# First batch's stack fill moved to direct SBUF-to-SBUF loads, with the second stack's clear moved to the Pool engine

A Trainium2 kernel in raw Bass, reviewed for correctness before it was run.

## The reference

~~~python
import numpy as np
import jax
import jax.numpy as jnp
def _softmax(x, axis=-1):
    return jax.nn.softmax(x, axis=axis)
def _gelu(x):
    return jax.nn.gelu(x, approximate=True)
def _silu(x):
    return jax.nn.silu(x)
def _sigmoid(x):
    return jax.nn.sigmoid(x)
def _layernorm(x, axis=-1, eps=1e-05):
    m = jnp.mean(x, axis=axis, keepdims=True)
    v = jnp.var(x, axis=axis, keepdims=True)
    return (x - m) / jnp.sqrt(v + eps)
def _scatter_add(tgt, idx, src, axis=0):
    return tgt.at[idx].add(src)
def _segment_sum(src, seg, n):
    return jax.ops.segment_sum(src, seg, n)
kernel_name = 'mk_adaln_d1_jaxref_r8_2bd802'
def setup_inputs(seed: int=0):
    np.random.seed(seed)
    _w = jnp.asarray
    def _L0_attn_setup():
        import jax, jax.numpy as jnp
        import numpy as np
        NUM_HEADS = 16
        LN_EPS = 1e-05
        FEAT_EPS = 0.0001
        key = jax.random.key(seed)
        ks = jax.random.split(key, 4)
        B, L, D = (2, 256, 128)
        scale = 0.02
        return {'x': jax.random.normal(ks[0], (B, L, D), dtype=jnp.float32), 'Wqkv': jax.random.normal(ks[1], (3 * D, D), dtype=jnp.float32) * scale, 'bqkv': jnp.zeros((3 * D,), dtype=jnp.float32), 'Wout': jax.random.normal(ks[2], (D, D), dtype=jnp.float32) * scale, 'bout': jnp.zeros((D,), dtype=jnp.float32), 'gamma': jnp.ones((D,), dtype=jnp.float32), 'beta': jnp.zeros((D,), dtype=jnp.float32)}
    _L0_attn_in = _L0_attn_setup()
    def _L0_ffn_setup():
        import jax, jax.numpy as jnp
        import numpy as np
        B, N, D, H, E = (4, 128, 128, 16, 8)
        DK = D // H
        HID = 4 * D
        EPS = 1e-05
        def _layernorm(x, w, b):
            m = jnp.mean(x, axis=-1, keepdims=True)
            v = jnp.mean(jnp.square(x - m), axis=-1, keepdims=True)
            return (x - m) * jax.lax.rsqrt(v + EPS) * w + b
        def _msa(x, w_qkv, w_proj):
            b, n, d = x.shape
            qkv = (x @ w_qkv).reshape(b, n, 3, H, DK)
            q = qkv[:, :, 0].transpose(0, 2, 1, 3)
            k = qkv[:, :, 1].transpose(0, 2, 1, 3)
            v = qkv[:, :, 2].transpose(0, 2, 1, 3)
            attn = jnp.einsum('bhnd,bhmd->bhnm', q, k) * (1.0 / np.sqrt(DK))
            attn = jax.nn.softmax(attn, axis=-1)
            y = jnp.einsum('bhnm,bhmd->bhnd', attn, v)
            y = y.transpose(0, 2, 1, 3).reshape(b, n, d)
            return y @ w_proj
        def _moe_mlp(x, gate_w, gate_b, w1, w2):
            b, n, d = x.shape
            xf = x.reshape(b * n, d)
            logits = xf @ gate_w + gate_b
            one_hot = jax.nn.one_hot(jnp.argmax(logits, axis=-1), E, dtype=xf.dtype)
            h = jax.nn.gelu(jnp.einsum('td,edh->teh', xf, w1), approximate=True)
            y = jnp.einsum('teh,ehd->ted', h, w2)
            out = jnp.einsum('te,ted->td', one_hot, y)
            return out.reshape(b, n, d)
        key = jax.random.key(seed)
        ks = jax.random.split(key, 8)
        s = 0.02
        return {'x': jax.random.normal(ks[0], (B, N, D), jnp.float32), 'ln1_w': jnp.ones((D,), jnp.float32), 'ln1_b': jnp.zeros((D,), jnp.float32), 'w_qkv': jax.random.normal(ks[1], (D, 3 * D), jnp.float32) * s, 'w_proj': jax.random.normal(ks[2], (D, D), jnp.float32) * s, 'ln2_w': jnp.ones((D,), jnp.float32), 'ln2_b': jnp.zeros((D,), jnp.float32), 'gate_w': jax.random.normal(ks[3], (D, E), jnp.float32) * s, 'gate_b': jnp.zeros((E,), jnp.float32), 'w1': jax.random.normal(ks[4], (E, D, HID), jnp.float32) * s, 'w2': jax.random.normal(ks[5], (E, HID, D), jnp.float32) * s}
    _L0_ffn_in = _L0_ffn_setup()
    _L0_c = _w((lambda *s: np.random.randn(*s).astype(np.float32) * 0.05)(8, 128))
    _L0_wmod = _w((lambda *s: np.random.randn(*s).astype(np.float32) * 0.05)(128, 6 * 128) * 128 ** (-0.5))
    _d = {'L0_attn_x': _L0_attn_in['x'], 'L0_attn_Wqkv': _L0_attn_in['Wqkv'], 'L0_attn_bqkv': _L0_attn_in['bqkv'], 'L0_attn_Wout': _L0_attn_in['Wout'], 'L0_attn_bout': _L0_attn_in['bout'], 'L0_attn_gamma': _L0_attn_in['gamma'], 'L0_attn_beta': _L0_attn_in['beta'], 'L0_ffn_ln1_w': _L0_ffn_in['ln1_w'], 'L0_ffn_ln1_b': _L0_ffn_in['ln1_b'], 'L0_ffn_w_qkv': _L0_ffn_in['w_qkv'], 'L0_ffn_w_proj': _L0_ffn_in['w_proj'], 'L0_ffn_ln2_w': _L0_ffn_in['ln2_w'], 'L0_ffn_ln2_b': _L0_ffn_in['ln2_b'], 'L0_ffn_gate_w': _L0_ffn_in['gate_w'], 'L0_ffn_gate_b': _L0_ffn_in['gate_b'], 'L0_ffn_w1': _L0_ffn_in['w1'], 'L0_ffn_w2': _L0_ffn_in['w2'], 'L0_c': _L0_c, 'L0_wmod': _L0_wmod}
    _x0 = _d['L0_attn_x']
    _d['L0_attn_x'] = jax.random.normal(jax.random.fold_in(jax.random.key(seed), 1), (8, 512, 128), dtype=_x0.dtype)
    del _x0
    return _d
def reference(L0_attn_x, L0_attn_Wqkv, L0_attn_bqkv, L0_attn_Wout, L0_attn_bout, L0_attn_gamma, L0_attn_beta, L0_ffn_ln1_w, L0_ffn_ln1_b, L0_ffn_w_qkv, L0_ffn_w_proj, L0_ffn_ln2_w, L0_ffn_ln2_b, L0_ffn_gate_w, L0_ffn_gate_b, L0_ffn_w1, L0_ffn_w2, L0_c, L0_wmod):
    def _L0_attn_ref(x, Wqkv, bqkv, Wout, bout, gamma, beta):
        import jax, jax.numpy as jnp
        import numpy as np
        NUM_HEADS = 16
        LN_EPS = 1e-05
        FEAT_EPS = 0.0001
        B, L, D = x.shape
        H = NUM_HEADS
        E = D // H
        qkv = x @ Wqkv.T + bqkv
        q, k, v = jnp.split(qkv, 3, axis=-1)
        q = q.reshape(B, L, H, E)
        k = k.reshape(B, L, H, E)
        v = v.reshape(B, L, H, E)
        q = (jax.nn.elu(q) + 1.0 + FEAT_EPS) / jnp.sqrt(jnp.asarray(E, q.dtype))
        k = jax.nn.elu(k) + 1.0 + FEAT_EPS
        kv = jnp.einsum('blhe,blhf->blhef', k, v)
        kv_cumsum = jnp.cumsum(kv, axis=1)
        k_cumsum = jnp.cumsum(k, axis=1)
        num = jnp.einsum('blhe,blhef->blhf', q, kv_cumsum)
        den = jnp.einsum('blhe,blhe->blh', q, k_cumsum)[..., None] + FEAT_EPS
        out = (num / den).reshape(B, L, D)
        out = out @ Wout.T + bout
        mu = jnp.mean(out, axis=-1, keepdims=True)
        var = jnp.var(out, axis=-1, keepdims=True)
        return (out - mu) / jnp.sqrt(var + LN_EPS) * gamma + beta
    def _L0_ffn_ref(x, ln1_w, ln1_b, w_qkv, w_proj, ln2_w, ln2_b, gate_w, gate_b, w1, w2):
        import jax, jax.numpy as jnp
        import numpy as np
        B, N, D, H, E = (4, 128, 128, 16, 8)
        DK = D // H
        HID = 4 * D
        EPS = 1e-05
        def _layernorm(x, w, b):
            m = jnp.mean(x, axis=-1, keepdims=True)
            v = jnp.mean(jnp.square(x - m), axis=-1, keepdims=True)
            return (x - m) * jax.lax.rsqrt(v + EPS) * w + b
        def _msa(x, w_qkv, w_proj):
            b, n, d = x.shape
            qkv = (x @ w_qkv).reshape(b, n, 3, H, DK)
            q = qkv[:, :, 0].transpose(0, 2, 1, 3)
            k = qkv[:, :, 1].transpose(0, 2, 1, 3)
            v = qkv[:, :, 2].transpose(0, 2, 1, 3)
            attn = jnp.einsum('bhnd,bhmd->bhnm', q, k) * (1.0 / np.sqrt(DK))
            attn = jax.nn.softmax(attn, axis=-1)
            y = jnp.einsum('bhnm,bhmd->bhnd', attn, v)
            y = y.transpose(0, 2, 1, 3).reshape(b, n, d)
            return y @ w_proj
        def _moe_mlp(x, gate_w, gate_b, w1, w2):
            b, n, d = x.shape
            xf = x.reshape(b * n, d)
            logits = xf @ gate_w + gate_b
            one_hot = jax.nn.one_hot(jnp.argmax(logits, axis=-1), E, dtype=xf.dtype)
            h = jax.nn.gelu(jnp.einsum('td,edh->teh', xf, w1), approximate=True)
            y = jnp.einsum('teh,ehd->ted', h, w2)
            out = jnp.einsum('te,ted->td', one_hot, y)
            return out.reshape(b, n, d)
        x = x + _msa(_layernorm(x, ln1_w, ln1_b), w_qkv, w_proj)
        x = x + _moe_mlp(_layernorm(x, ln2_w, ln2_b), gate_w, gate_b, w1, w2)
        return x
    x = L0_attn_x
    mod = (_silu(L0_c) @ L0_wmod).reshape(L0_c.shape[0], 6, 1, -1)
    sa, ca, ga, sb, cb, gb = (mod[:, 0], mod[:, 1], mod[:, 2], mod[:, 3], mod[:, 4], mod[:, 5])
    ga = (2 * (ga >= 0) - 1) * jnp.maximum(jnp.abs(ga), 0.25)
    gb = (2 * (gb >= 0) - 1) * jnp.maximum(jnp.abs(gb), 0.25)
    h = _layernorm(x, axis=-1) * (1 + ca) + sa
    x = x + ga * _L0_attn_ref(h, L0_attn_Wqkv, L0_attn_bqkv, L0_attn_Wout, L0_attn_bout, L0_attn_gamma, L0_attn_beta)
    h = _layernorm(x, axis=-1) * (1 + cb) + sb
    x = x + gb * _L0_ffn_ref(h, L0_ffn_ln1_w, L0_ffn_ln1_b, L0_ffn_w_qkv, L0_ffn_w_proj, L0_ffn_ln2_w, L0_ffn_ln2_b, L0_ffn_gate_w, L0_ffn_gate_b, L0_ffn_w1, L0_ffn_w2)
    return x
_drawn_inputs = setup_inputs
def setup_inputs(seed=0):
    import zlib
    import numpy as np
    out = dict(_drawn_inputs(seed))
    spreads = {'L0_attn_bqkv': (0.0, 0.1),
     'L0_attn_bout': (0.0, 0.1),
     'L0_attn_gamma': (1.0, 0.2),
     'L0_attn_beta': (0.0, 0.375),
     'L0_ffn_ln1_w': (1.0, 0.6),
     'L0_ffn_ln1_b': (0.0, 0.8),
     'L0_ffn_ln2_w': (1.0, 0.6),
     'L0_ffn_ln2_b': (0.0, 0.8),
     'L0_ffn_gate_b': (0.0, 0.691)}
    factors = {'L0_attn_Wqkv': 4.199,
     'L0_ffn_w_qkv': 8.0,
     'L0_ffn_w_proj': 8.0,
     'L0_ffn_gate_w': 4.675,
     'L0_ffn_w1': 4.294,
     'L0_ffn_w2': 4.208}
    for name, (base, spread) in spreads.items():
        noise = np.random.default_rng([zlib.crc32(name.encode()), seed]).standard_normal(out[name].shape)
        drawn = base * np.exp(spread * noise) if base else spread * noise
        out[name] = jnp.asarray(drawn.astype(out[name].dtype))
    for name, factor in factors.items():
        out[name] = (out[name] * factor).astype(out[name].dtype)
    return out
~~~

## The kernel before

This version passed the check below.

Parts that the change does not touch are left out, as marked.

~~~python
import concourse.bass as bass
from concourse import mybir
from contextlib import ExitStack
import math
F32 = mybir.dt.float32
BF16 = mybir.dt.bfloat16
I32 = mybir.dt.int32
U32 = mybir.dt.uint32
ALU = mybir.AluOpType
ACT = mybir.ActivationFunctionType
AX = mybir.AxisListType.X
P = 128
B = 8
L = 512
D = 128
H = 16
E = D // H
C = L // P
T = B * C
NE = 8
HID = 4 * D
HC = HID // P
MT = T + NE - 1
G = 4
GH = H // G
VW = 32
S = H // 2
PRODUCTS, KR = 8, 8 * E - 1
HALF = P // 2
LN_EPS = 1e-5
FEAT_EPS = 1e-4
NM = 6
HS = D + NE
LAG = 2
SLOTS = 10
ROW = 3 * D + 1
REGION = (T + 1) * P
R4, XIN = 4, 20
EARLY = B - 2
NA = C * EARLY - NE + 1
Q_PART = (0, 0, 0, 1, 1, 2)
K_PART = (0, 1, 2, 0, 1, 0)
LIN_HALF = [(p // GH) % 2 for p in range(H)]
LIN_SLOT = [GH * (p // (2 * GH)) + p % GH for p in range(H)]
SOFT_HALF = [(p % GH) // 2 for p in range(H)]
SOFT_SLOT = [2 * (p // GH) + p % 2 for p in range(H)]
C_ID = 0
C_CAUSAL = C_ID + P
C_HMASK = C_CAUSAL + P
C_BEFORE = C_HMASK + H
C_ONES = C_BEFORE + P
C_STARTS = C_ONES + P
C_INDEX = C_STARTS + MT
C_FIRST = C_INDEX + P
C_LEFT = C_FIRST + NE
C_ROW = C_LEFT + T
C_ALL = C_ROW + 1
class Buffers:
    pass
def adaln_kernel(nc, x, wqkv, bqkv, wout, bout, gamma, beta, ln1_w, ln1_b, w_qkv, w_proj,
# ... lines 61 to 68 left out
    with top:
        def sb(name, shape, dt=F32, ctx=top):
            return ctx.enter_context(nc.sbuf_tensor(name, shape, dt))
        k.bank = [top.enter_context(nc.psum_tensor(f"bank{i}", [P, 4 * P], F32)) for i in range(4)]
        k.pair = [top.enter_context(nc.psum_tensor(f"pair{i}", [P, 8 * P], F32)) for i in range(2)]
# ... lines 74 to 78 left out
        k.h_tiles = k.h_all[:].rearrange("p (t s) -> p t s", s=HS)
        k.qs = [sb(f"q_stack{i}", [P, S, L], BF16) for i in range(2)]
        k.ks = [sb(f"k_stack{i}", [P, S, L], BF16) for i in range(2)]
        k.vp = [sb(f"values{i}", [P, C, H, E + 1]) for i in range(2)]
        k.s_stk = [top.enter_context(nc.semaphore(f"stacks{i}")) for i in range(2)]
# ... lines 84 to 116 left out
        k.linear_dram = nc.dram_tensor("linear_parts", [B, 6, P, L], BF16).ap()
        k.softmax_dram = nc.dram_tensor("softmax_parts", [B, 6, P, L], BF16).ap()
        k.mod_dram = nc.dram_tensor("modulation", [5, B, D], F32).ap()
        k.rows_dram = nc.dram_tensor("token_rows", [NE * REGION, ROW], F32).ap()
# ... lines 121 to 128 left out
        k.s_w = top.enter_context(nc.semaphore("experts_weights_in"))
        k.s_rs = [top.enter_context(nc.semaphore(f"rows_stored{i}")) for i in range(SLOTS)]
        k.s_sc = top.enter_context(nc.semaphore("results_stored"))
        program(nc, k)
SILU, CT, QUERY, PROJECT, WO, SETUP = 3, 4, 7, 13, 16, 27
N_SMALL = 7 * 16
N_PROJECTION = 8 * 16
N_MODULATIONS = 2 * 16
def small_loads(nc, sp, k, sem):
# ... lines 138 to 146 left out
    with nc.allow_non_contiguous_dma("columns of gains and shifts"):
        for dst, src in loads:
            sp.dma_start(dst, src).then_inc(sem, 16)
    assert 16 * len(loads) == N_SMALL
def projection_loads(sp, k, sem):
# ... lines 152 to 154 left out
def modulation_loads(sp, k, sem):
# ... lines 156 to 158 left out
    sp.dma_start(k.gb_all[:].rearrange("p (o f) -> p o f", o=1),
                 k.mod_dram[4:5].rearrange("o b d -> o (b d)").unsqueeze(0).to_broadcast([P, 1, B * D])
                 ).then_inc(sem, 16)
def wait(eng, sem, value):
    if isinstance(value, int) and value <= 0:
        return
    eng.wait_ge(sem, value)
def store_parts(sp, dst, parts, stored):
    sp.dma_start(dst.rearrange("z p l -> p z l"), parts[:]).then_inc(stored, 16)
QUERY_PART, KEY_PART = (0, 0, 0, 1, 1, 2), (0, 1, 2, 0, 1, 0)
STACK_LOADS = [(side, i) for i in range(6) for side in range(2)]
N_STACK = len(STACK_LOADS) * 16
def load_stack(eng, k, dram, u, b, side, i, loaded):
    dst = (k.ks if side else k.qs)[u][i:P:PRODUCTS].rearrange("p s l -> p (s l)")
    part = 3 * side + (KEY_PART if side else QUERY_PART)[i]
    eng.dma_start(dst, dram[b, part].rearrange("(h s) l -> h (s l)", s=S)).then_inc(loaded, 16)
def carve(space):
    at = [0]
    names = "abcd"
    def piece(shape, dt=F32, parts=P):
        n = math.prod(shape) // (2 if dt is BF16 else 1)
        ap = space[0:parts, at[0]:at[0] + n]
        at[0] += n
        if dt is BF16:
            ap = ap.bitcast(BF16)
        axes = names[0:len(shape)]
        sizes = {axis: size for axis, size in zip(axes, shape)}
        return ap.rearrange("p (" + " ".join(axes) + ") -> p " + " ".join(axes), **sizes) if len(shape) > 1 else ap
    return piece
def program(nc, k):
    with ExitStack() as ctx, ExitStack() as early:
        def sem(name):
            return ctx.enter_context(nc.semaphore(name))
        def sem_early(name):
            return early.enter_context(nc.semaphore(name))
        qs, ks, vp, ones = k.qs, k.ks, k.vp, k.ones
        W = C * D
        NS = 2 * C
        NL = C * G // 2
# ... lines 198 to 201 left out
        a_ex, a_r1 = a([2, L]), a([2, L])
        a_parts = a([6, L], BF16)
        raw = carve(k.c_space)
        wl_raw, wo_raw, wo_pos, bv_raw = raw([3, D]), raw([D]), raw([D]), raw([D])
        ws_raw, wm, ct = raw([3 * D]), raw([NM * D]), raw([B])
        c_raw, c_exp, c_rec, c_silu = (raw([D], parts=B) for i in range(4))
        gamma_r, beta_r = raw([D], parts=B), raw([D], parts=B)
        sgn, mag, mrow = raw([2, D], parts=B), raw([2, D], parts=B), raw([5, D], parts=B)
        spad = [b([C - 1, H * VW]) for i in range(2)]
        nt = b([2, G * P])
# ... lines 212 to 242 left out
        w_s_mr, w_s_md, w_s_f = sem_early("modulation_rows"), sem_early("modulation_stored"), sem_early("filled")
        w_s_z = sem_early("stacks_cleared")
        w_s_o, w_s_sm, w_s_ml, w_s_pl = (sem_early("ones_stored"), sem_early("small_loads"),
                                         sem_early("modulations_in"), sem_early("projection_in"))
# ... lines 247 to 249 left out
        a_s_pj, a_s_ex, a_s_rl, a_s_ph = sem_early("a_projected"), sem_early("a_exp"), sem_early("a_relu"), sem_early("a_features")
        a_s_p1, a_s_r1, a_s_p2, a_s_p3 = sem_early("a_part1"), sem_early("a_rest1"), sem_early("a_part2"), sem_early("a_part3")
        a_s_v, a_s_vc, a_s_kt, a_s_kc = sem_early("a_v"), sem_early("a_v_copied"), sem_early("a_k_transposed"), sem_early("a_k_copied")
        a_s_ps = sem_early("a_parts_stored")
        s_init, s_pad, s_vp = sem_early("b_init"), sem_early("b_states_cleared"), sem_early("b_values")
        s_at, s_am, s_sm, s_sp = sem_early("b_products"), sem_early("b_masked"), sem_early("b_state"), sem_early("b_state_masked")
        s_nm, s_nt, s_tr = sem_early("b_numerators"), sem_early("b_numerators_out"), sem_early("b_turned")
        s_rc, s_on, s_ot, s_oc = sem_early("b_reciprocals"), sem_early("b_normalised"), sem_early("b_output_turned"), sem_early("b_output_copied")
# ... lines 258 to 277 left out
        def unit(g):
            return 0 <= g < B * NL
        def of(a, b):
            return a[:, b * W:(b + 1) * W]
# ... lines 282 to 289 left out
        def feature(b, z):
            return k.fq_all[:, b * L:(b + 1) * L] if z == 0 else a_fk[:]
        STEPS = range(-3, B + 1)
        d_s_vp = sem("d_values")
# ... lines 294 to 307 left out
        END = T - C
        LAST = END - C
# ... lines 310 to 313 left out
        NB = B * G
        USES = 5
        SCALE = E ** -0.5
# ... lines 317 to 320 left out
        def score_bank(s):
            t = s - (NB - 2) * 16
            return b_s[s % len(b_s)] if t < 0 else b_t[t % len(b_t)]
        def early_bank(m):
            return ring[m % 2 if m < 16 else m % len(ring)]
        def row_slot(f):
            i = (f + 6) % SLOTS
            return rows_low[:, i] if i < C else rows_high[:, i - C]
        def dispatched(f):
            return (f - 6) // C if f >= 6 and f % C == 2 and f < END else -1
        def dispatch_at(b):
            return D + D * gated(C * b + 6)
# ... lines 333 to 338 left out
        LATE = (B - 2, B - 1)
        early.close()
        room = carve(qs[0][:].rearrange("p s l -> p (s l)").bitcast(F32))
        xt, gate = [room([P]) for i in range(R4)], [room([D]) for i in range(R4)]
        token_u = ctx.enter_context(nc.sbuf_tensor("e_token_u", [P, MT], U32))
        xin = [(k.v_all if i < XIN // 2 else k.x_all)[:, i % (XIN // 2) * ROW:(i % (XIN // 2) + 1) * ROW] for i in range(XIN)]
        w1c = [k.h_all[:, i * HID:(i + 1) * HID] for i in range(R4)]
        hid = [k.fq_all[:, i * HC * P:(i + 1) * HC * P] for i in range(R4)]
        yo = [(k.places if i < T else k.gb_all)[:, i % T * D:(i % T + 1) * D] for i in range(MT)]
        e_s_in = [sem(f"e_tile_in{i}") for i in range(XIN)]
        e_s_t, e_s_xt, e_s_w1, e_s_up, e_s_g, e_s_dn, e_s_gt, e_s_yo, e_s_tk = (
# ... lines 350 to 352 left out
        b_up, b_dn, b_e = [k.bank[5], k.bank[6]], [k.bank[2], k.bank[4]], k.bank[7]
        def expert_of(eng, j):
            return eng.value_load(k.expert_i[0:1, j:j + 1], min_val=0, max_val=NE - 1)
        def weights_in(eng, z):
            with nc.allow_non_contiguous_dma("columns of biases"):
                for half in range(2):
                    rows_of = k.wqkv[z * D:(z + 1) * D, :].rearrange("(s h e) d -> h e s d", h=2, e=E)
                    bias_of = k.bqkv[z * D:(z + 1) * D].rearrange("(s h e o) -> h e s o", h=2, e=E, o=1)
                    eng.dma_start(wl_raw[64 * half:64 * half + 64, z, :], rows_of[half]).then_inc(w_s_l, 16)
                    eng.dma_start(k.bq2[64 * half:64 * half + 64, z:z + 1], bias_of[half]).then_inc(w_s_l, 16)
        with nc.Block() as block:
            @block.sync
            def _(sp):
                def rows(n):
                    sp.wait_ge(d_s_mc, n + 1)
                    u, g = (n // G) % 2, n % G
                    for half in range(2):
                        r = HALF * half + KR
                        sp.dma_start(qs[u][r:r + 1, 2 * g:2 * g + 2, :], mt[8 * half:8 * half + 8, n % 2, :]
                                     ).then_inc(d_s_row[n % 2], 16)
                def softmax_parts_out(b):
                    sp.wait_ge(c_s_p3, 2 * b + 2)
                    store_parts(sp, k.softmax_dram[b], c_parts, c_s_ps)
                def weights(e):
                    if e == 0:
# ... lines 378 to 384 left out
                xv = k.x.rearrange("b (c p) d -> p (b c) d", p=P)
                def x_in(first, n, loaded):
                    sp.dma_start(k.tiles(k.x_all[:], T)[:, first * C:(first + n) * C, :],
                                 xv[:, first * C:(first + n) * C, :]).then_inc(loaded, 16)
                sp.dma_start(c_raw, k.c_in).then_inc(w_s_c, 16)
                x_in(0, 1, w_s_x[0])
                sp.dma_start(k.cst[:], k.consts).then_inc(w_s_k, 16)
                sp.dma_start(wm, k.wmod).then_inc(w_s_k, 16)
                weights_in(sp, 1)
                for p in range(0, H, GH):
                    vrows = k.wqkv[2 * D:3 * D, :].rearrange("(j h e) d -> h j e d", h=2, e=E)
                    sp.dma_start(wl_raw[E * p:E * (p + GH), 2, :],
                                 vrows[LIN_HALF[p], LIN_SLOT[p]:LIN_SLOT[p] + GH]).then_inc(w_s_b, 16)
                sp.dma_start(bv_raw, row(k.bqkv[2 * D:3 * D], P, D)).then_inc(w_s_b, 16)
                x_in(1, 1, w_s_x[1])
                sp.dma_start(wo_raw, k.wout).then_inc(w_s_s, 16)
                sp.dma_start(gamma_r, row(k.gamma, B, D)).then_inc(w_s_s, 16)
                sp.dma_start(beta_r, row(k.beta, B, D)).then_inc(w_s_s, 16)
                sp.dma_start(ws_raw, k.w_qkv).then_inc(w_s_s, 16)
                for i in range(2, B, 2):
                    x_in(i, 2, w_s_x[2])
                small_loads(nc, sp, k, w_s_sm)
                for s in STEPS:
                    a, b = s + 1, s - 3
                    if has(a):
                        sp.wait_ge(a_s_p3, 2 * a + 2)
                        store_parts(sp, k.linear_dram[a], a_parts, a_s_ps)
                        if a == 0:
                            sp.wait_ge(w_s_mr, 5)
                            sp.dma_start(k.mod_dram.rearrange("i b d -> b i d"), mrow).then_inc(w_s_md, 16)
                        sp.wait_ge(a_s_ps, 16 * (a + 1))
                        wait(sp, s_at, NL * (a - 1))
                        sp.wait_ge(w_s_z, 2 if a == 0 else 4)
                        for load in STACK_LOADS if a else STACK_LOADS[0::2]:
                            load_stack(sp, k, k.linear_dram, a % 2, a, *load, k.s_stk[a % 2])
                        if a == 0:
                            sp.wait_ge(w_s_md, 16)
                            sp.wait_ge(k.s_stk[0], N_STACK)
                            modulation_loads(sp, k, w_s_ml)
                            sp.wait_ge(w_s_f, 4)
                            sp.wait_ge(w_s_z, 4)
                            for u in range(2):
                                for half in range(2):
                                    r = HALF * half + KR
                                    sp.dma_start(ks[u][r:r + 1, :, :], ones[:]).then_inc(w_s_o, 16)
                            projection_loads(sp, k, w_s_pl)
                    if s >= B - 1:
                        n = s - (B - 1)
                        sp.wait_ge(s_at, NL * (B - 1 + n))
                        sp.wait_ge(c_s_ps, 16 * (n + 1))
                        for load in STACK_LOADS:
                            load_stack(sp, k, k.softmax_dram, n, n, *load, k.s_stk[n])
                    if s == B:
                        rows(0)
                    if has(b):
                        softmax_parts_out(b)
                for n in range(NB):
# ... lines 442 to 451 left out
                    if g == 0 and 1 <= b < B - 1:
                        wait(sp, d_s_pv, n * C)
                        for load in STACK_LOADS:
                            load_stack(sp, k, k.softmax_dram, (b + 1) % 2, b + 1, *load, k.s_stk[(b + 1) % 2])
                    if n == 2 * G:
                        sp.wait_ge(w_s_o, 4 * 16)
# ... lines 458 to 480 left out
            def _(pool):
# ... lines 482 to 489 left out
                def a_last_part(a, z):
                    pool.wait_ge(a_s_p2, 2 * a + z + 1)
                    pool.tensor_tensor(a_parts[:, 3 * z + 2, :], a_r1[:, z, :], a_parts[:, 3 * z + 1, :],
                                       ALU.subtract).then_inc(a_s_p3, 1)
                def c_rstd(b, m):
                    pool.wait_ge(c_s_ve[m], b + 1)
# ... lines 496 to 526 left out
                def values_out(b):
                    if b < 2:
                        pool.wait_ge(s_nm, NL * (B - 1 + b))
                        pool.wait_ge(c_s_vc, b + 1)
                    wait(pool, d_s_pv, (b - 1) * (G * C))
# ... lines 532 to 573 left out
                def scatter(f):
                    pool.wait_ge(d_s_po, f // C + 1)
                    if f < END:
                        pool.wait_ge(d_s_xy, f + 1)
                    else:
                        pool.wait_ge(d_s_xe, 4)
                    if f < LAST:
                        pool.wait_ge(d_s_xn, f + 1)
                    else:
                        pool.wait_ge(d_s_xl, f - LAST + 1)
                    pool.indirect_dma_start(k.rows_dram, bass.IndirectOffsetOnAxis(ap=k.pos_u[:, f:f + 1], axis=0),
                                            row_slot(f), None, bounds_check=NE * REGION - 1, oob_is_err=False
                                            ).then_inc(k.s_rs[(f + 6) % SLOTS], 16)
                def rows_of(f):
# ... lines 588 to 602 left out
                    after()
                    wait(pool, d_s_fb, f - SLOTS + LAG + 1 if f >= SLOTS else 0)
                    wait(pool, k.s_rs[(f + 6) % SLOTS], 16 * (f // SLOTS))
                    if f == C:
                        pool.wait_ge(d_s_pd, 16)
                    pool.tensor_scalar(row_slot(f)[:, 0:D], cen[:], rs[:], None, ALU.mult).then_inc(d_s_xn, 1)
                    row_rest(f)
                pool.memset(k.halfneg[:], -0.5).then_inc(w_s_f, 1)
                for u in range(2):
                    pool.memset(k.vp[u][:], 1.0).then_inc(w_s_f, 1)
                for u in range(2):
                    pool.memset(spad[u][:], 0.0).then_inc(s_pad, 1)
                pool.memset(ones[:], 1.0).then_inc(w_s_f, 1)
                pool.wait_ge(w_s_f, 1)
                for s in STEPS:
                    if s == 1:
                        pool.wait_ge(w_s_ml, N_MODULATIONS)
                    for d in range(NL):
                        if d == 0 and has(s + 1):
                            a_last_part(s + 1, 0)
                        if d == 0 and has(s - 2):
                            c_rstd(s - 2, 1)
                        if d == 1 and has(s + 1) and s + 1:
                            a_last_part(s + 1, 1)
                        if d == 1 and has(s - 2):
                            h_ready(s - 2)
                        if d == 2 and has(s - 3):
                            c_last_part(s - 3, 0)
                        if d == 3:
                            if has(s + 3):
                                a_rstd(s + 3)
# ... lines 634 to 720 left out
            def _(pe):
                def products(g):
                    b, d = g // NL, g % NL
                    c, hp, u = d // 2, d % 2, b % 2
                    if d == 0:
                        pe.wait_ge(k.s_stk[u], (b // 2 + 1) * N_STACK)
                    wait(pe, s_am, 2 * g)
                    for j in range(GH):
                        for gg in range(2):
                            p = GH * (2 * hp + gg) + j
                            rows = slice(HALF * LIN_HALF[p], HALF * LIN_HALF[p] + KR)
                            last = pe.matmul(b_at[gg][:, j * P:(j + 1) * P],
                                             ks[u][rows, LIN_SLOT[p], c * P:(c + 1) * P],
                                             qs[u][rows, LIN_SLOT[p], c * P:(c + 1) * P], start=True, stop=True)
                    last.then_inc(s_at, 1)
                def before(g):
                    b, d = g // NL, g % NL
                    c, hp, u = d // 2, d % 2, b % 2
                    if hp == 0:
# ... lines 740 to 748 left out
                def numerators(g):
                    b, d = g // NL, g % NL
                    c, hp, u = d // 2, d % 2, b % 2
                    pe.wait_ge(s_am, 2 * g + 2)
# ... lines 753 to 838 left out
                def max_scores(m, x, bank):
                    b, g = m // G, m % G
                    if g == 0 and x == 0:
                        pe.wait_ge(k.s_stk[b % 2], (B // 2 + b // 2 + 1) * N_STACK)
                    qt, half, slot = x // 4, x % 2, 2 * g + x // 2 % 2
                    rows = half_rows(half, 0)
# ... lines 845 to 849 left out
                def scores(n, kt, i):
# ... lines 851 to 870 left out
                    pe.matmul(score_bank(s)[:], ks[u][rows, 2 * g + x, kt * P:(kt + 1) * P],
                              qs[u][rows, 2 * g + x, :], start=True, stop=True).then_inc(d_s_s, 1)
                def values(n, kt):
                    b, g = n // G, n % G
# ... lines 875 to 920 left out
                def early_maximum(m):
                    if m == 0:
                        pe.wait_ge(s_am, 2 * B * NL)
                    elif m == 18:
                        pe.wait_ge(s_on, B * C)
                    elif m == 19:
                        pe.wait_ge(s_yc, B * C)
                    wait(pe, d_s_mr, m - 1 if m < 18 else m - 3 if m > 19 else 0)
                    max_scores(m // 16, m % 16, early_bank(m))
                def late_turn(b, bank):
# ... lines 931 to 976 left out
                def step(n, kt):
# ... lines 978 to 997 left out
                    bank = ring_bank(n, kt, 4)
                    pe.wait_ge(d_s_mr, (n + 2) * 16 + 4 * kt + 1 if ahead else NB * 16)
                    if kt == 0 and n + 1 < NB:
                        turn_maxima(n + 1, bank)
# ... lines 1002 to 1168 left out
            def _(dve):
                def masked(g):
                    dve.wait_ge(s_at, g + 1)
                    wait(dve, s_nm, g - 1)
                    for gg in range(2):
# ... lines 1174 to 1212 left out
                def silu():
# ... lines 1214 to 1222 left out
                    assert step[0] == CT
                def positions(dst, src, half):
                    done(dve.tensor_copy(
                        dst.rearrange("p (a h f) -> p a h f", a=2, h=2)[:, :, half, :].rearrange("p a (j e) -> p a j e", e=E),
# ... lines 1227 to 1283 left out
                def a_stats(a):
                    dve.wait_ge(w_s_x[min(a, 2)], 16 if a < 2 else 16 * 3)
                    stats(k.x_all, a, a_st, a_mv, a_ve[:], a_s_st, a_s_mv, a_s_ve, a_s_nb)
                def c_stats(b, m):
                    if m == 0:
                        dve.wait_ge(s_yc, C * (b + 1))
                    elif m == 1:
                        dve.wait_ge(c_s_x, b + 1)
                    else:
                        dve.wait_ge(c_s_h, b + 1)
                    stats((k.v_all, k.x_all, k.h_all)[m], b, c_st[:, m], c_mv[:, m], c_ve[:, m, :],
# ... lines 1295 to 1303 left out
                def a_rest(a, z):
                    dve.wait_ge(a_s_p1, 2 * a + z + 1)
                    wait(dve, a_s_p3, 2 * a + z - 1 if a != 1 else 2)
                    dve.tensor_tensor(a_r1[:, z, :], feature(a, z), a_parts[:, 3 * z, :], ALU.subtract).then_inc(a_s_r1, 1)
                def a_values(a):
                    dve.wait_ge(a_s_v, a + 1)
# ... lines 1310 to 1328 left out
                def add(f, bank):
                    dve.wait_ge(d_s_fp, f + 1)
                    y = h[:, f, 0:HS if gated(f) else D]
                    dve.tensor_tensor(y, y, bank[:, 0:HS if gated(f) else D], ALU.add).then_inc(d_s_fh, 1)
                choice = [0]
                def chosen(ins):
# ... lines 1335 to 1376 left out
                def table(late, total):
                    j0, n = (NA, MT - NA) if late else (0, NA)
                    starts, index = k.cst[:, C_STARTS:C_STARTS + T], k.cst[:, C_INDEX:C_INDEX + n]
                    at = slice(j0, j0 + n)
# ... lines 1381 to 1402 left out
                    if late:
                        made_one(dve.tensor_tensor(shifted[:], taken[:], base[:], ALU.subtract))
                        all_made()
                        made_one(dve.tensor_scalar(shifted[:], shifted[:], float(P), None, ALU.mult))
                    else:
                        made_one(dve.tensor_scalar(shifted[:], base[:], -float(P), None, ALU.mult))
                        made_one(dve.tensor_scalar(taken[:], end[:], float(NA), None, ALU.min))
# ... lines 1410 to 1448 left out
                    for f in range(END, T):
                        wait(dve, k.s_rs[(f + 6) % SLOTS], stored((f + 6) % SLOTS, f))
                    dve.tensor_tensor(d_on[:], h[:, END:T, 0:D], gb, ALU.mult).then_inc(d_s_xe, 1)
                    dve.tensor_copy(rows[:, :, D:2 * D], gb).then_inc(d_s_xe, 1)
                    dve.tensor_copy(rows[:, :, 3 * D:ROW], k.ids[:, END:T].unsqueeze(2)).then_inc(d_s_xe, 1)
                    dve.wait_ge(d_s_xe, 3)
                    dve.tensor_tensor(rows[:, :, 2 * D:3 * D], k.tiles(k.x_all[:, END * D:T * D], C), d_on[:], ALU.add
                                      ).then_inc(d_s_xe, 1)
                def late_piece(n, kt):
                    if n == 1 and kt == 2:
                        gate_bias(ring_bank(1, 1, 4))
                def gate_bias(bank):
                    dve.wait_ge(d_s_gp, 1)
                    dve.tensor_tensor(h[:, LAG:T + LAG, D:HS], k.rep(bank[:, 0:NE], T), k.rep(k.gateb[:], T), ALU.add
                                      ).then_inc(d_s_gb, 1)
                def cleared(u):
                    for stack in (ks, qs):
                        dve.memset(stack[u][:].bitcast(F32), 0.0).then_inc(w_s_z, 1)
                cleared(0)
                for s in STEPS:
                    for d in range(NL):
                        g = s * NL + d
                        if unit(g):
                            masked(g)
                        if d % 2 == 1 and chunk((g - 3) // 2):
                            normalise((g - 3) // 2)
                        if d % 2 == 1 and chunk((g - 5) // 2):
                            output((g - 5) // 2)
                        if d == 0:
                            if has(s - 3):
                                c_rest(s - 3, 0)
                            if has(s - 2):
                                c_stats(s - 2, 1)
                        if d == 1 and has(s - 3):
# ... lines 1483 to 1485 left out
                                a_stats(s + 3)
                            if has(s + 1) and s != -1:
                                state_masked(s + 1)
                        if s == 0 and d == 0:
                            dve.wait_ge(s_pad, 2)
                            state_masked(0)
                        if s == -3 and d == 3:
                            silu()
                            projection_weights()
                        if s == -1 and d == 0:
                            dve.wait_ge(a_s_p2, 2)
                            dve.tensor_tensor(a_parts[:, 5, :], a_r1[:, 1, :], a_parts[:, 4, :], ALU.subtract
                                              ).then_inc(a_s_p3, 1)
                            a_values(0)
                            modulations()
                            cleared(1)
                        if s == -1 and d == 7:
                            output_weights()
                        if d == 3 and has(s - 2):
                            c_stats(s - 2, 2)
                        if d == 4:
                            if has(s + 2):
                                a_relu(s + 2, 0)
                            if has(s - 1):
                                c_stats(s - 1, 0)
                        if d == 5 and has(s + 2):
                            a_relu(s + 2, 1)
                            if s + 2:
                                a_values(s + 2)
                            a_feature(s + 2, 0)
                        if d == 6 and has(s + 2):
# ... lines 1517 to 1547 left out
                def end_stats(i):
                    for c in range(C):
                        dve.wait_ge(d_s_fh, LAST + c + 1 if i == 0 else END + 1)
                        dve.bn_stats(st4[:, i, c, :], h[:, LAST + C * i + c, 0:D]).then_inc(d_s_st, 1)
                    dve.wait_ge(d_s_st, C * i + C)
# ... lines 1553 to 1614 left out
            def _(act):
# ... lines 1616 to 1622 left out
                def values(b):
                    act.wait_ge(a_s_vc, b + 1)
                    if b == 0:
                        act.wait_ge(w_s_f, 3)
                    wait(act, s_nm, NL * (b - 1))
                    act.activation(vp[b % 2][:, :, :, 0:E], of(k.v_all, b).rearrange("p (c h e) -> p c h e", c=C, h=H),
                                   ACT.Copy).then_inc(s_vp, 1)
# ... lines 1630 to 1632 left out
                    for c in range(C):
                        last = act.activation(a_xn[:, c * D:(c + 1) * D], tile(k.x_all, a, c), ACT.Identity,
                                              bias=a_nb[:, c:c + 1], scale=a_rs[:, c:c + 1])
                    last.then_inc(a_s_xn, 1)
                def a_h_out(a):
                    act.wait_ge(a_s_tr, a + 1)
                    if a == 0:
                        act.wait_ge(w_s_v, QUERY)
                    act.activation(a_ht[:], b_x[:], ACT.Identity, bias=k.sat[:, a:a + 1], scale=k.ca1t[:, a:a + 1]
                                   ).then_inc(a_s_ht, 1)
                def a_exp(a, z):
                    act.wait_ge(a_s_pj, 2 * a + z + 1)
                    act.activation(a_ex[:, z, :], (b_x, b_y)[z][:], ACT.Exp, bias=k.bq2[:, z:z + 1]).then_inc(a_s_ex, 1)
                def a_first_part(a, z):
                    act.wait_ge(a_s_ph, 2 * a + z + 1)
                    wait(act, a_s_ps, 16 * a)
                    act.activation(a_parts[:, 3 * z, :], feature(a, z), ACT.Copy).then_inc(a_s_p1, 1)
                def a_second_part(a, z):
                    act.wait_ge(a_s_r1, 2 * a + z + 1)
                    act.activation(a_parts[:, 3 * z + 1, :], a_r1[:, z, :], ACT.Copy).then_inc(a_s_p2, 1)
                def a_key_out(a):
                    act.wait_ge(a_s_kt, a + 1)
                    act.activation(h_of(a), k.tiles(b_y[:], C), ACT.Copy).then_inc(a_s_kc, 1)
                def c_normed(b, m):
                    act.wait_ge(c_s_nb[m], b + 1)
                    if m == 0:
                        wait(act, c_s_h, b)
                    elif m == 2:
                        wait(act, c_s_tr, b)
                    for c in range(C):
                        last = act.activation((c_xn if m == 2 else c_t)[:, c * D:(c + 1) * D],
                                              tile((k.v_all, k.x_all, k.h_all)[m], b, c), ACT.Identity,
                                              bias=c_nb[:, m, c:c + 1], scale=c_rs[:, m, c:c + 1])
# ... lines 1666 to 1693 left out
                def d_output_out(f, bank):
                    act.wait_ge(d_s_fb, f + 1)
                    n = 2 * D if gated(f) else D
                    if dispatched(f) >= 0:
                        n += C * NE + NE * (dispatched(f) == EARLY - 1)
# ... lines 1699 to 1735 left out
                for s in STEPS:
                    for d in range(NL):
                        g = s * NL + d
                        if d % 2 == 0 and chunk((g - 2) // 2):
                            numerators_out((g - 2) // 2)
# ... lines 1741 to 1751 left out
                                act.activation(mrow[:, 3, :], k.bank[3][0:B, D:2 * D], ACT.Copy).then_inc(w_s_mr, 1)
                                a_normed(s + 2)
                                a_key_out(s + 1)
                            if has(s - 3):
                                c_first_part(s - 3, 1)
                        if d == 1:
                            if has(s + 1):
                                values(s + 1)
                            if has(s - 2):
                                c_normed(s - 2, 1)
                            if has(s - 3):
                                c_second_part(s - 3, 0)
                        if d == 2:
                            if has(s + 2):
                                a_h_out(s + 2)
                            if s == -1:
                                act.wait_ge(a_s_ps, 16)
                                act.wait_ge(w_s_z, 2)
                                for load in STACK_LOADS[1::2]:
                                    load_stack(act, k, k.linear_dram, 0, 0, *load, k.s_stk[0])
                            if has(s - 3):
                                c_values_out(s - 3)
                                c_second_part(s - 3, 1)
                        if d == 4:
                            if has(s + 2):
                                a_exp(s + 2, 0)
                                a_exp(s + 2, 1)
                            if has(s - 2):
                                c_normed(s - 2, 2)
                        if d == 5 and s == B:
                            maxima_out(0, b_num)
                        if d == 5 and has(s - 1):
                            c_normed(s - 1, 0)
                        if d == 6:
                            if has(s - 2):
# ... lines 1787 to 1853 left out
_INS = ['L0_attn_x', 'L0_attn_Wqkv', 'L0_attn_bqkv', 'L0_attn_Wout', 'L0_attn_bout', 'L0_attn_gamma', 'L0_attn_beta',
# ... lines 1855 to 1874 left out
def kernel(**inputs):
# ... lines 1876 to 1881 left out
    for name, a in [(n, inputs[n]) for n in _INS] + [("consts", constants())]:
        a = _np.ascontiguousarray(a)
        arrays[f"in_{name}_dram"] = a
        args.append(nc.dram_tensor(f"in_{name}_dram", a.shape, _mybir.dt.from_np(a.dtype), kind="ExternalInput").ap())
    out = nc.dram_tensor("out_0_dram", (B, L, D), F32, kind="ExternalOutput").ap()
# ... lines 1887 to 1890 left out
~~~

## The change

For batch 0 the three-way split features no longer go out to `linear_dram` and back. The sync queue copies each slice of `a_parts` straight into `qs[0]` and `ks[0]` as soon as that slice is ready, so the first linear-attention products can start sooner. Stack 1 is now zeroed by Pool at step 0 instead of by the Vector engine, and the Scalar engine gives up its half of the batch-0 loads. The store counts on `a_s_ps` drop by one batch, and batch 1's first part waits for the direct loads to finish before it overwrites `a_parts`.

~~~diff
--- before.py
+++ after.py
@@ -171,8 +171,12 @@
 def load_stack(eng, k, dram, u, b, side, i, loaded):
     dst = (k.ks if side else k.qs)[u][i:P:PRODUCTS].rearrange("p s l -> p (s l)")
     part = 3 * side + (KEY_PART if side else QUERY_PART)[i]
     eng.dma_start(dst, dram[b, part].rearrange("(h s) l -> h (s l)", s=S)).then_inc(loaded, 16)
+def load_stack_direct(eng, k, parts, u, side, i, loaded):
+    dst = (k.ks if side else k.qs)[u][i:P:PRODUCTS]
+    part = 3 * side + (KEY_PART if side else QUERY_PART)[i]
+    eng.dma_start(dst.rearrange("p s l -> p (s l)"), parts[:, part, :]).then_inc(loaded, 16)
 def carve(space):
     at = [0]
     names = "abcd"
     def piece(shape, dt=F32, parts=P):
@@ -402,23 +406,35 @@
                 sp.dma_start(beta_r, row(k.beta, B, D)).then_inc(w_s_s, 16)
                 sp.dma_start(ws_raw, k.w_qkv).then_inc(w_s_s, 16)
                 for i in range(2, B, 2):
                     x_in(i, 2, w_s_x[2])
+                sp.wait_ge(w_s_z, 2)
+                for part in range(3):
+                    for side in range(2):
+                        if part == 0:
+                            sp.wait_ge(a_s_p1, side + 1)
+                        elif part == 1:
+                            sp.wait_ge(a_s_p2, side + 1)
+                        else:
+                            sp.wait_ge(a_s_p3, side + 1)
+                        for i in range(6):
+                            if (KEY_PART if side else QUERY_PART)[i] == part:
+                                load_stack_direct(sp, k, a_parts, 0, side, i, k.s_stk[0])
                 small_loads(nc, sp, k, w_s_sm)
                 for s in STEPS:
                     a, b = s + 1, s - 3
                     if has(a):
-                        sp.wait_ge(a_s_p3, 2 * a + 2)
-                        store_parts(sp, k.linear_dram[a], a_parts, a_s_ps)
+                        if a:
+                            sp.wait_ge(a_s_p3, 2 * a + 2)
+                            store_parts(sp, k.linear_dram[a], a_parts, a_s_ps)
+                            sp.wait_ge(a_s_ps, 16 * a)
+                            wait(sp, s_at, NL * (a - 1))
+                            sp.wait_ge(w_s_z, 4)
+                            for load in STACK_LOADS:
+                                load_stack(sp, k, k.linear_dram, a % 2, a, *load, k.s_stk[a % 2])
                         if a == 0:
                             sp.wait_ge(w_s_mr, 5)
                             sp.dma_start(k.mod_dram.rearrange("i b d -> b i d"), mrow).then_inc(w_s_md, 16)
-                        sp.wait_ge(a_s_ps, 16 * (a + 1))
-                        wait(sp, s_at, NL * (a - 1))
-                        sp.wait_ge(w_s_z, 2 if a == 0 else 4)
-                        for load in STACK_LOADS if a else STACK_LOADS[0::2]:
-                            load_stack(sp, k, k.linear_dram, a % 2, a, *load, k.s_stk[a % 2])
-                        if a == 0:
                             sp.wait_ge(w_s_md, 16)
                             sp.wait_ge(k.s_stk[0], N_STACK)
                             modulation_loads(sp, k, w_s_ml)
                             sp.wait_ge(w_s_f, 4)
@@ -614,8 +630,12 @@
                     pool.memset(spad[u][:], 0.0).then_inc(s_pad, 1)
                 pool.memset(ones[:], 1.0).then_inc(w_s_f, 1)
                 pool.wait_ge(w_s_f, 1)
                 for s in STEPS:
+                    if s == 0:
+                        pool.wait_ge(w_s_z, 2)
+                        for stack in (ks, qs):
+                            pool.memset(stack[1][:].bitcast(F32), 0.0).then_inc(w_s_z, 1)
                     if s == 1:
                         pool.wait_ge(w_s_ml, N_MODULATIONS)
                     for d in range(NL):
                         if d == 0 and has(s + 1):
@@ -1460,12 +1480,10 @@
                 def gate_bias(bank):
                     dve.wait_ge(d_s_gp, 1)
                     dve.tensor_tensor(h[:, LAG:T + LAG, D:HS], k.rep(bank[:, 0:NE], T), k.rep(k.gateb[:], T), ALU.add
                                       ).then_inc(d_s_gb, 1)
-                def cleared(u):
-                    for stack in (ks, qs):
-                        dve.memset(stack[u][:].bitcast(F32), 0.0).then_inc(w_s_z, 1)
-                cleared(0)
+                for stack in (ks, qs):
+                    dve.memset(stack[0][:].bitcast(F32), 0.0).then_inc(w_s_z, 1)
                 for s in STEPS:
                     for d in range(NL):
                         g = s * NL + d
                         if unit(g):
@@ -1497,9 +1515,8 @@
                             dve.tensor_tensor(a_parts[:, 5, :], a_r1[:, 1, :], a_parts[:, 4, :], ALU.subtract
                                               ).then_inc(a_s_p3, 1)
                             a_values(0)
                             modulations()
-                            cleared(1)
                         if s == -1 and d == 7:
                             output_weights()
                         if d == 3 and has(s - 2):
                             c_stats(s - 2, 2)
@@ -1644,9 +1661,11 @@
                     act.wait_ge(a_s_pj, 2 * a + z + 1)
                     act.activation(a_ex[:, z, :], (b_x, b_y)[z][:], ACT.Exp, bias=k.bq2[:, z:z + 1]).then_inc(a_s_ex, 1)
                 def a_first_part(a, z):
                     act.wait_ge(a_s_ph, 2 * a + z + 1)
-                    wait(act, a_s_ps, 16 * a)
+                    if a == 1:
+                        act.wait_ge(k.s_stk[0], N_STACK)
+                    wait(act, a_s_ps, 16 * (a - 1))
                     act.activation(a_parts[:, 3 * z, :], feature(a, z), ACT.Copy).then_inc(a_s_p1, 1)
                 def a_second_part(a, z):
                     act.wait_ge(a_s_r1, 2 * a + z + 1)
                     act.activation(a_parts[:, 3 * z + 1, :], a_r1[:, z, :], ACT.Copy).then_inc(a_s_p2, 1)
@@ -1763,13 +1782,8 @@
                                 c_second_part(s - 3, 0)
                         if d == 2:
                             if has(s + 2):
                                 a_h_out(s + 2)
-                            if s == -1:
-                                act.wait_ge(a_s_ps, 16)
-                                act.wait_ge(w_s_z, 2)
-                                for load in STACK_LOADS[1::2]:
-                                    load_stack(act, k, k.linear_dram, 0, 0, *load, k.s_stk[0])
                             if has(s - 3):
                                 c_values_out(s - 3)
                                 c_second_part(s - 3, 1)
                         if d == 4:
~~~

## The check

The check is the build for the chip, then a run in the instruction-level simulator with its race detector on. The run must end, and the outputs must be finite and agree with the reference within bounds. The ways it can end:

A. it passes
B. a data race: two accesses to the same memory (SBUF, PSUM or DRAM) that nothing orders, a PSUM bank conflict among them
C. a semaphore race: a wait that different increments can meet, or an increment or clear that is not ordered with a wait and can change what the wait sees
D. deadlock or hang: instructions wait on each other for ever, whether the build finds the cycle, the simulator stops, or the run times out
E. NaN or inf turns up in an output or on the way
F. wrong values: finite, but they differ from the reference by more than the check allows
G. a read of memory that was never written or still holds another tile's data, or an access out of bounds
H. the build refuses the kernel: no space, an operand or instruction that the hardware rules do not allow, or a check of the builder such as low-precision accumulation
I. the chip stops the program with an error

## The review, before the run

**Per-slice waits in the SP preamble (least trusted).** The new loop waits on `a_s_p1`, `a_s_p2` and `a_s_p3` at `side + 1`, reading value 1 as "query slice ready" and value 2 as "key slice ready".
- For `a_s_p1` and `a_s_p2`, the shown increments are all on ACT (`a_first_part`, `a_second_part`), so one queue's order gives value 1 its meaning.
- `a_s_p3` differs for batch 0. Pool's `a_last_part(0, 0)` writes `a_parts[:, 2, :]` after `pool.wait_ge(a_s_p2, 1)`.
- The z=1 call on Pool is skipped by `has(s + 1) and s + 1`. DVE does it at `s == -1 and d == 0`, writing `a_parts[:, 5, :]` after `dve.wait_ge(a_s_p2, 2)`.
- Both increment `a_s_p3` by 1. Neither waits for the other, and no third engine links them.

`sp.wait_ge(a_s_p3, 1)` for side 0 can therefore be met by DVE's increment while Pool is still writing slice 2. SP would then start `load_stack_direct` of `parts[:, 2, :]` into `qs[0][5:P:8]`.

Pool has the earlier threshold, so it often wins, but that is timing and not order. The old code waited for the total, `2 * a + 2` = 2. `a_rest` also avoids the value 1 on purpose: `2 * a + z - 1 if a != 1 else 2`. The new wait is ambiguous, and the read behind it is unordered with Pool's write.

**Counts on `k.s_stk[0]`.** The query parts give 3+2+1 loads and the key parts 3+2+1, so 12 × 16 = 192 = `N_STACK`. ACT's half is removed, so later thresholds still hold. Safe.

**Reuse of `a_parts`.** ACT's `a_first_part(1, z)` waits for `k.s_stk[0]` ≥ 192, so all direct reads have finished. The later slices of batch 1 follow from it through `a_s_p1`, `a_s_r1` and `a_s_p2`. Safe.

**`a_s_ps`.** Stores now exist only for a ≥ 1. SP waits `16 * a` after storing batch a, and ACT waits `16 * (a - 1)` before overwriting. Both are consistent. An unseen wait for `16 * B` would hang, since the total is now 112.

**`w_s_z`.** DVE adds 2. Pool waits for 2 before adding its own 2, so value 2 can only mean stack 0 is clear. SP waits for 4 before the ones rows and before batch 1's loads into stack 1. Safe.

**Deadlock.** SP now holds `small_loads` until the batch-0 slices exist. The visible producers of those slices do not wait on `w_s_sm`. The unseen body of `projection_weights` is a small risk. SP's wait for `w_s_z` ≥ 4 at s = -1 needs Pool to reach s = 0. The visible Pool waits on that path do not need SP's later work; `w_s_ml` is waited on only at s = 1.

**Shapes and layout.** The destination is [16, 4096] at partitions i + 8h and the source is [128, 512]. Both walk 65536 elements in the order (h, s, l), the same mapping as the DRAM form. The passing kernel already copies with unlike shapes, `qs[u][r:r + 1, 2 * g:2 * g + 2, :]` from eight rows of `mt`. dtypes are BF16 on both sides, so there is no cast.

**Uninitialised reads.** The unloaded rows 6 and 7 of each group of eight come from the DVE memset, and SP waits for it. `products` reads rows 0 to 62 of each half, so it does not touch the late ones row. Safe.

**Numerics.** The same values go to the same places, so there is no change if the order holds.

The detector may report the ambiguous wait itself or the unordered access to `a_parts[:, 2, :]`. The wait comes first.

Chances: A 6%, B 15%, C 69%, D 5%, E 1%, F 1%, G 1%, H 2%, I 0%.

Forecast: C.

## The result

The version failed with a semaphore race.

~~~text
SemaphoreRace: SP (I-89) waits for semaphore $150 a_part3 >= 1, which can be met by Pool (I-1109) (incremented it to 1) and also by DVE (I-10625) (incremented it to 2): on hardware the wait may pass after either.
~~~

## The repair

A later version passed the same check. Against the failing version:

~~~diff
--- before.py
+++ after.py
@@ -409,19 +409,19 @@
                     x_in(i, 2, w_s_x[2])
                 sp.wait_ge(w_s_z, 2)
                 for part in range(3):
                     for side in range(2):
                         if part == 0:
                             sp.wait_ge(a_s_p1, side + 1)
                         elif part == 1:
                             sp.wait_ge(a_s_p2, side + 1)
                         else:
-                            sp.wait_ge(a_s_p3, side + 1)
+                            sp.wait_ge(a_s_p3, 2)
                         for i in range(6):
                             if (KEY_PART if side else QUERY_PART)[i] == part:
                                 load_stack_direct(sp, k, a_parts, 0, side, i, k.s_stk[0])
                 small_loads(nc, sp, k, w_s_sm)
                 for s in STEPS:
                     a, b = s + 1, s - 3
                     if has(a):
                         if a:
                             sp.wait_ge(a_s_p3, 2 * a + 2)
~~~

## Why

**The fault.** The new preamble loop on SP waits for the third slices with `sp.wait_ge(a_s_p3, side + 1)`. For `side` 0 this is a wait for 1, meant as "the query's third slice is ready".

In batch 0 two engines increment `a_s_p3`:
- Pool runs `a_last_part(0, 0)`. It waits with `pool.wait_ge(a_s_p2, 2 * a + z + 1)`, which is 1 here. It writes `a_parts[:, 2, :]` and adds 1.
- Pool's call for z = 1 is skipped by `if d == 1 and has(s + 1) and s + 1:`, because `s + 1` is 0. DVE does that work under `if s == -1 and d == 0:`. It waits with `dve.wait_ge(a_s_p2, 2)`, writes `a_parts[:, 5, :]` and adds 1.

ACT raises `a_s_p2` to 1 and then to 2. This says when each subtraction may start, not which finishes first. DVE can pass its wait for 2 while Pool has not finished or even started. `a_rest` adds no order in batch 0: its waits on `a_s_p3` there are for -1 and 0, and `wait` skips both.

So value 1 has two possible meanings: slice 2 written by Pool, or slice 5 written by DVE. The message names these two: "can be met by Pool (I-1109) (incremented it to 1) and also by DVE (I-10625) (incremented it to 2)". In that run Pool came first. The report is about the other order, which nothing forbids.

Behind this wait stands one load, `i` = 5 of the query side, the only entry of `QUERY_PART` equal to 2. It copies `a_parts[:, 2, :]` into `qs[0][5:P:8]`. If DVE's increment met the wait, the load could read the slice before Pool had written it.

The version before had no such wait. It stored all six slices after `sp.wait_ge(a_s_p3, 2 * a + 2)`, which is 2 for batch 0.

**The repair.** One line changes: `sp.wait_ge(a_s_p3, 2)` for both sides. In batch 0 there are exactly two increments, so 2 is reached only after both subtractions have completed, in either order.

A batch-1 increment cannot fill the count:
- The third increment of `a_s_p3`, from Pool's `a_last_part(1, 0)`, needs `a_s_p2` ≥ 3, which needs `a_s_r1` ≥ 3 and `a_s_p1` ≥ 3.
- That needs `a_first_part(1, 0)`, which waits for `k.s_stk[0]` ≥ 12 × 16 = 192.
- All twelve direct loads, the third-slice ones included, must land first.

This is a cure, not a silencing. The query's third-slice load now follows Pool's write by a real order. Its cost is that this load may wait for the key's slice as well. For `side` 1 the value was already 2.

**What had nothing to do with it.** The `side + 1` waits on `a_s_p1` and `a_s_p2` stay in the passing version; the visible increments of each are on ACT alone. These parts also stay as they were and passed:
- the Pool memset of stack 1,
- the shifted `a_s_ps` counts,
- ACT's wait on `k.s_stk[0]`,
- the removal of ACT's half of the loads.

**Not settled.** No run shows DVE finishing first, or what the outputs of the failing version would have been. A separate semaphore for DVE's increment, with the key's load waiting on it and the other waits on `a_s_p3` recounted, should also separate the two meanings and keep the early start (not run).

## On a chip

Yes, it could do harm: if DVE's subtraction finished first, the load could copy stale bytes of `a_parts[:, 2, :]` into batch 0's query stack, giving wrong values without an error. This rests on the code and on the Trainium skill's "Trainium Architecture — The Big Picture", which says that engines run in parallel and synchronise only through semaphores. How often that order would occur is not shown.

## The review in hindsight

The review named the cause and the letter. The deciding step was to ask who increments `a_s_p3` in batch 0, not only how often. It read the skip `has(s + 1) and s + 1` on Pool together with DVE's block at `s == -1 and d == 0`, and noted that "Neither waits for the other". It then found support in `a_rest`, whose `2 * a + z - 1 if a != 1 else 2` keeps clear of the value 1.

Two small flaws remain. "Pool has the earlier threshold, so it often wins" rests on no measured time, although the argument does not need it. "The wait comes first" settles C against B without giving a reason. A firmer reason would be that the wait itself can be met by either increment, whatever the later load touches.

## What to carry to other kernels

When a change lowers a wait from the total of a semaphore to a value in between, list every increment that can land before the wait passes, whatever its intended place in the count, together with its engine. An in-between value names particular work if the increments are ordered, for example when they come from compute instructions of one engine's queue, or if the increments beyond it cannot land before the wait passes, as in the repair; DMAs issued from one queue may complete out of order. Look for special cases that move one trip's work to another engine, as batch 0's z = 1 slice moves here. If two engines feed the count, check whether the wait is for the total of both, and whether an increment of a later trip could fill that total early.
